# A change to a kernel

A Trainium2 kernel in raw Bass. Each change is traced through the code before it is run; then its result is given, and at the end why.

## The inputs

The reference program's inputs, by name, type and shape:

~~~text
x: float32 [4, 256, 256]
ctx_512: float32 [4, 256, 64]
g_xattn: float32 [1]
g_ffn: float32 [1]
L0_xattn_W0: float32 [8, 64, 32]
L0_xattn_a_self0: float32 [8, 32]
L0_xattn_a_neigh0: float32 [8, 32]
L0_xattn_b0: float32 [8, 32]
L0_xattn_W1: float32 [8, 256, 32]
L0_xattn_a_self1: float32 [8, 32]
L0_xattn_a_neigh1: float32 [8, 32]
L0_xattn_b1: float32 [8, 32]
L0_ffn_Wg1: float32 [8, 256]
L0_ffn_Wg2: float32 [8, 8]
L0_ffn_Wup: float32 [8, 128, 256]
L0_ffn_bup: float32 [8, 128]
L0_ffn_Wdown: float32 [8, 256, 128]
L0_ffn_bdown: float32 [8, 256]
~~~

## The kernel

This version passes the check below. Parts that the changes do not touch are left out, as marked.

~~~python
from contextlib import ExitStack
import numpy as np
import concourse.bass as bass
from concourse import mybir
ALU = mybir.AluOpType
ACT = mybir.ActivationFunctionType
AX = mybir.AxisListType
F32 = mybir.dt.float32
F32R = mybir.dt.float32r
BF16 = mybir.dt.bfloat16
I32 = mybir.dt.int32
U32 = mybir.dt.uint32
P = 128
B, N, D = 4, 256, 256
FIN = 64
H, FO = 8, 32
E, HE = 8, 128
T = B * N
NT = T // P
C = N // P
# ... lines 21 to 25 left out
HID_SLOTS = 4
# ... lines 27 to 35 left out
def build(nc, x, ctx_t, w0, small, w1, bias_2, b0_r, b1_r, wup, wdown, bdown_2, check_w, avec, out):
    with ExitStack() as stack:
        def sb(name, shape, dt=F32):
            return stack.enter_context(nc.sbuf_tensor(name, shape, dt))
        def sem(name):
            return stack.enter_context(nc.semaphore(name))
        x_sb = sb("x_sb", [P, NT, D])
# ... lines 43 to 48 left out
        gates = sb("gates", [P, 2])
# ... lines 50 to 53 left out
        wdown_sb = sb("wdown_sb", [P, E, D])
        bdown_sb = sb("bdown_sb", [P, D])
# ... lines 56 to 58 left out
        wdown_hi, wdown_lo = sb("wdown_hi", [P, E, D], F32R), sb("wdown_lo", [P, E, D], F32R)
        bdown_parts = sb("bdown_parts", [P, D], F32R)
# ... lines 61 to 63 left out
        ident_bf = sb("ident_bf", [P, P], BF16)
        ones = sb("ones", [P, P])
        ones_r = sb("ones_r", [P, N], F32R)
        pick = sb("pick", [P, E, P], F32R)
        expert_no = sb("expert_no", [P, E])
# ... lines 69 to 78 stand in the diff
        peaks = sb("peaks", [P, P])
        peak_max = sb("peak_max", [P, 1])
# ... lines 81 to 98 left out
        xn = sb("xn", [P, NT, D])
        xt_hi, xt_lo = sb("xt_hi", [P, B, C, N], F32R), sb("xt_lo", [P, B, C, N], F32R)
# ... lines 101 to 105 left out
        lidx = sb("lidx", [P, NT, 8], U32)
# ... lines 107 to 111 left out
        same, hit0, prob0 = sb("same", [P, C, 2, E]), sb("hit0", [P, C, 2, E]), sb("prob0", [P, C, 2])
# ... lines 113 to 115 left out
        score_t = sb("score_t", [P, B, N], F32R)
        act_sb = sb("act_sb", [P, SILU_SLOTS, N])
        hid = sb("hid", [P, 2, N])
        hid_hi, hid_lo = sb("hid_hi", [P, HID_SLOTS, N], F32R), sb("hid_lo", [P, HID_SLOTS, N], F32R)
        out_sb = sb("out_sb", [P, NT, D])
        pick_f = out_sb[:, 0:E * P // D, :].rearrange("k a (b n) -> k (a b) n", n=P)
        def slots(t):
            flat = t.rearrange("p b c n -> p (b c n)") if len(t.shape) == 4 else t.rearrange("p a b -> p (a b)")
            return [flat[:, k * C * N:(k + 1) * C * N].rearrange("p (c n) -> p c n", c=C) for k in range(4)]
        gz, gexp, pr, alpha_t = slots(elu_exp[:])
# ... lines 126 to 137 left out
        nmax = sb("nmax", [P, C])
        psum_p = sb("psum_p", [P, C])
# ... lines 140 to 146 stand in the diff
            sem(n) for n in ("ctx_ld", "ctx2_ld", "w0_ld", "small_ld", "w1_ld", "bias_ld", "wup_ld", "wdown_ld", "bdown_ld", "check_ld"))
        warm_rdy, warm_mm = sem("warm_rdy"), sem("warm_mm")
        raw_zero, ident_bf_rdy, ident_rdy, pick_raw, pick_rdy, consts_rdy, ones_r_rdy, gates_rdy, bias_zero, bdown_zero, score_zero, ctx_ones = (
            sem(n) for n in ("raw_zero", "ident_bf_rdy", "ident_rdy", "pick_raw", "pick_rdy", "consts_rdy", "ones_r_rdy",
                             "gates_rdy", "bias_zero", "bdown_zero", "score_zero", "ctx_ones"))
        wup_hi_rdy, wup_lo_rdy = sem("wup_hi_rdy"), sem("wup_lo_rdy")
# ... lines 153 to 161 stand in the diff
        peaks_part, peaks_rdy, peaks_mm, peak_max_rdy, peak_diag_rdy, peaks_all_mm, peaks_all_rdy = (
            sem(n) for n in ("peaks_part", "peaks_rdy", "peaks_mm", "peak_max_rdy", "peak_diag_rdy", "peaks_all_mm",
                             "peaks_all_rdy"))
        check_step, xsq_rdy, flag_step, good_rdy, good_mm, flag_rdy = (
            sem(n) for n in ("check_step", "xsq_rdy", "flag_step", "good_rdy", "good_mm", "flag_rdy"))
        stat_rdy, mv_rdy, veps_rdy, rstd_rdy, shift_rdy, xn_rdy, xn2_rdy, xt_mm, xt_hi_rdy, xt_lo_rdy = (
            sem(n) for n in ("stat_rdy", "mv_rdy", "veps_rdy", "rstd_rdy", "shift_rdy", "xn_rdy", "xn2_rdy", "xt_mm",
                             "xt_hi_rdy", "xt_lo_rdy"))
        gate_mm, gate_in_rdy, gate_h_rdy, logit_step, ldiff_rdy, lidx_rdy, lth_rdy, score_step, first_step, score_rdy, score_mm, score_t_rdy = (
            sem(n) for n in ("gate_mm", "gate_in_rdy", "gate_h_rdy", "logit_step", "ldiff_rdy", "lidx_rdy", "lth_rdy",
                             "score_step", "first_step", "score_rdy", "score_mm", "score_t_rdy"))
        up_mm, pick_mm, silu_rdy, hid_rdy, hid_hi_rdy, hid_lo_rdy, down_mm, first_half_mm, out_rdy, stored = (
            sem(n) for n in ("up_mm", "pick_mm", "silu_rdy", "hid_rdy", "hid_hi_rdy", "hid_lo_rdy", "down_mm", "first_half_mm", "out_rdy",
                             "stored"))
        g_bc_ld, g_graph_ld, g_stat, g_mv, g_vec, g_sqrt, g_feat_mm, g_feat, g_diag, g_row_mm, g_max, g_exp = (
            sem(n) for n in ("g_bc_ld", "g_graph_ld", "g_stat", "g_mv", "g_vec", "g_sqrt", "g_feat_mm", "g_feat", "g_diag",
                             "g_row_mm", "g_max", "g_exp"))
        g_alpha, g_alpha_mm, g_alpha_t, g_out_mm, g_z, g_neg, g_zexp, g_h, g_h_mm, g_h_t, g_xa = (
            sem(n) for n in ("g_alpha", "g_alpha_mm", "g_alpha_t", "g_out_mm", "g_z", "g_neg", "g_zexp", "g_h", "g_h_mm",
# ... lines 181 to 188 left out
        def pair(b):
            return slice(C * b, C * b + C)
        def act_out(n):
# ... lines 192 to 199 stand in the diff
            return slice(q * EQ * HE, (q + 1) * EQ * HE), slice(q * EQ, (q + 1) * EQ)
        def on_general(eng, body):
# ... lines 202 to 209 left out
        def _(sp):
            def load_x(b):
                sp.dma_start(x_sb[:, pair(b), :], x[b].rearrange("(c p) d -> p c d", p=P)).then_inc(x_in[b], 16)
            sp.dma_start(w0_sb[:], w0).then_inc(w0_ld, 16)
            load_x(0)
            sp.dma_start(w1_sb[:], w1).then_inc(w1_ld, 16)
            load_x(1)
            sp.wait_ge(bias_zero, 1)
            sp.dma_start(bias_sb[0:33:32, :], bias_2).then_inc(bias_ld, 16)
            load_x(2)
            sp.dma_start(small_sb[:], small).then_inc(small_ld, 16)
            load_x(3)
            sp.dma_start(wup_sb[:], wup).then_inc(wup_ld, 16)
            sp.dma_start(wdown_sb[:], wdown).then_inc(wdown_ld, 16)
            sp.wait_ge(bdown_zero, 1)
            sp.dma_start(bdown_sb[0:2 * E, :], bdown_2).then_inc(bdown_ld, 16)
# ... lines 226 to 231 stand in the diff
                    sp.dma_start(out[b].rearrange("(c p) d -> p c d", p=P), out_sb[:, pair(b), :]).then_inc(stored, 16)
                for t in range(C):
                    sp.wait_ge(out_rdy, NT * (run + 1) - C + t + 1)
                    sp.dma_start(out[B - 1, t * P:(t + 1) * P, :], out_sb[:, NT - C + t, :]).then_inc(stored, 16)
                sp.wait_ge(stored, 16 * (B - 1 + C) * (run + 1))
            store(0)
            def general():
                sp.dma_start(b_bc[:, 0, :], b0_r.broadcast_to([P, H * FO])).then_inc(g_bc_ld, 16)
                sp.dma_start(b_bc[:, 1, :], b1_r.broadcast_to([P, H * FO])).then_inc(g_bc_ld, 16)
                for k in range(4):
                    sp.dma_start(a_bc[k][:, 0, :], avec[k].rearrange("h o -> (h o)").rearrange("(a n) -> a n", a=1)
                                 .broadcast_to([P, H * FO])).then_inc(g_bc_ld, 16)
                with sp.Fori(0, B) as b:
                    sp.wait_ge(g_xa, b + 1)
                    sp.dma_start(ctxt_b, ctx_t[:, bass.ds(b * N, N)]).then_inc(g_graph_ld, 16)
                store(1)
            on_general(sp, general)
        def row_power(pool, run, b):
            nb = run * B + b
            pool.wait_ge(veps_rdy, 2 * nb + 2)
            nc.gpsimd.tensor_tensor(rstd[:, pair(b)], veps[:, pair(b)], powers[:, 0:C], ALU.pow).then_inc(rstd_rdy, 1)
            pool.wait_ge(rstd_rdy, nb + 1)
            nc.gpsimd.tensor_tensor(shift[:, pair(b)], nmean[:, pair(b)], rstd[:, pair(b)], ALU.mult).then_inc(shift_rdy, 1)
        def scores(pool, run, b):
            nb = run * B + b
            r = pair(b)
# ... lines 258 to 264 left out
            pool.wait_ge(lidx_rdy, C * (nb + 1))
            link(nc.gpsimd.tensor_copy(lidx_f[:, r, 0:2], lidx[:, r, 0:2]))
            pool.wait_ge(lth_rdy, nb + 1)
            link(nc.gpsimd.tensor_scalar(prob[:, 0, r], lth[:, r], 0.5, 0.5, ALU.mult, ALU.add), False)
            link(nc.gpsimd.tensor_scalar(prob[:, 1, r], lth[:, r], -0.5, 0.5, ALU.mult, ALU.add))
            for k in range(2):
                for t in range(C * b, C * b + C):
                    link(nc.gpsimd.tensor_scalar(hit[:, k, t, :], expert_no[:], lidx_f[:, t, k:k + 1], prob[:, k, t:t + 1],
                                                 ALU.is_equal, ALU.mult), k == 1 and t == C * b + C - 1)
# ... lines 274 to 277 left out
            if nb == 1:
# ... lines 279 to 286 left out
        def _(pool):
            nc.gpsimd.memset(ident_bf[:], 0.0).then_inc(raw_zero, 1)
# ... lines 289 to 291 left out
            nc.gpsimd.affine_select(out=ident_bf[:], in_=ident_bf[:], compare_op=ALU.not_equal, fill=1.0, base=0,
                                    pattern=[[-1, P]], channel_multiplier=1).then_inc(ident_bf_rdy, 1)
# ... lines 294 to 302 left out
                           allow_small_or_imprecise_dtypes=True).then_inc(consts_rdy, 1)
            nc.gpsimd.memset(ones[:], 1.0).then_inc(consts_rdy, 1)
# ... lines 305 to 319 stand in the diff
                nc.gpsimd.tensor_tensor(wup_lo[:, :, cols], wup_sb[:, :, cols], wup_hi[:, :, cols].bitcast(F32),
                                        ALU.subtract).then_inc(wup_lo_rdy, 1)
            def wdown_part(q):
                _, es = quarter(q)
# ... lines 324 to 336 stand in the diff
            pool.wait_ge(bdown_ld, 32)
            nc.gpsimd.tensor_copy(bdown_parts[:], bdown_sb[:]).then_inc(bdown_hi_rdy, 1)
            pool.wait_ge(bdown_hi_rdy, 1)
            nc.gpsimd.tensor_tensor(bdown_parts[32:KS, :], bdown_sb[32:KS, :], bdown_parts[32:KS, :].bitcast(F32),
                                    ALU.subtract).then_inc(bdown_rdy, 1)
            pool.wait_ge(bdown_rdy, 1)
            wdown_part(2)
            wdown_part(3)
# ... lines 345 to 369 left out
            def check_rows():
                pool.wait_ge(xsq_rdy, NT)
                ts(rms[:], xsq[:], 1.0 / D, EPS, ALU.mult, ALU.add)
                tt(rms[:], rms[:], powers[:, NT:2 * NT], ALU.pow)
                tt(lead[:], top[:, :, 0], top[:, :, 1], ALU.subtract)
                ts(size[:], top[:, :, 0], -1.0, 0.0, ALU.mult, ALU.max)
# ... lines 376 to 393 left out
        def act_xt(act, run, b):
            act.wait_ge(xt_mm, run * B + b + 1)
            nc.scalar.copy(xt_hi[:, b, :, :], both(XT)).then_inc(xt_hi_rdy, 1)
# ... lines 397 to 401 left out
        def act_gate(act, run, b):
            act.wait_ge(gate_in_rdy, run * B + b + 1)
            nc.scalar.activation(gate_h[:, pair(b), :], gate_in[:, pair(b), :], ACT.Tanh).then_inc(gate_h_rdy, 1)
        def act_diff(act, run, b):
            act.wait_ge(ldiff_rdy, run * B + b + 1)
            nc.scalar.activation(lth[:, pair(b)], ldiff[:, pair(b)], ACT.Tanh, scale=0.5).then_inc(lth_rdy, 1)
        def act_silu(act, run, k):
# ... lines 409 to 412 left out
            nc.scalar.activation(act_out(n), bank[:, UP[n % 2], 0:N], ACT.Silu,
                                 bias=bup_sb[:, k % E:k % E + 1]).then_inc(silu_rdy, 1)
        def act_hid(act, run, k):
# ... lines 416 to 419 left out
            nc.scalar.copy(hid_hi[:, n % HID_SLOTS, :], hid[:, n % 2, :]).then_inc(hid_hi_rdy, 1)
        def act_experts(act, run, extra):
            for i in range(STEPS + PICK_LAG):
                b, e = i // E, i % E
                if i < STEPS:
                    act_silu(act, run, i)
                    if b >= 1 and e == 2:
                        act_gate(act, run, b)
                    if b >= 1 and e == 3:
                        act_diff(act, run, b)
                if i >= PICK_LAG:
                    act_hid(act, run, i - PICK_LAG)
                if e == 2 and b + 1 < B:
                    act_norm(act, run, b + 1, range(C))
                if e == 4 and b + 1 < B:
                    act_xt(act, run, b + 1)
                for step in extra.get(i, ()):
                    step()
                if run == 0 and 12 <= i < 12 + NT:
                    t = i - 12
                    nc.scalar.activation(out_sq(t), x_sb[:, t, :], ACT.Square, accum_out=xsq[:, t:t + 1]).then_inc(xsq_rdy, 1)
# ... lines 441 to 443 left out
        def _(act):
            act.dma_start(ctx_sb[0:FIN, 0:N], ctx_t[:, 0:N]).then_inc(ctx_ld, 16)
            act.dma_start(ctx_sb[0:FIN, N:T], ctx_t[:, N:T]).then_inc(ctx2_ld, 16)
            nc.scalar.preload_act_table(ACT.Exp)
# ... lines 448 to 459 stand in the diff
            def exp0(b):
                act.wait_ge(neg0_rdy, b + 1)
                nc.scalar.activation(elu_exp[:, b, :, :], elu_exp[:, b, :, :], ACT.Exp, scale=-1.0).then_inc(exp0_rdy, 1)
            def minus1(b):
                act.wait_ge(feat1_mm, b + 1)
                nc.scalar.activation(elu_exp[:, b, :, :], both(FEAT1[b]), ACT.Relu, scale=-1.0).then_inc(neg1_rdy, 1)
            def exp1(b):
                act.wait_ge(neg1_rdy, b + 1)
                nc.scalar.activation(elu_exp[:, b, :, :], elu_exp[:, b, :, :], ACT.Exp, scale=-1.0).then_inc(exp1_rdy, 1)
            def wdown_part(q):
                _, es = quarter(q)
                act.wait_ge(wdown_ld, 16)
                nc.scalar.copy(wdown_hi[:, es, :], wdown_sb[:, es, :]).then_inc(wdown_hi_rdy, 1)
            def wup_part(q):
                cols, _ = quarter(q)
                act.wait_ge(wup_ld, 16)
                nc.scalar.copy(wup_hi[:, :, cols], wup_sb[:, :, cols]).then_inc(wup_hi_rdy, 1)
            minus0(0)
            exp0(0)
# ... lines 479 to 501 stand in the diff
            exp1(2)
            act_gate(act, 0, 0)
            minus1(3)
            act_diff(act, 0, 0)
# ... lines 506 to 512 stand in the diff
                    act.wait_ge(g_vec, b * VEC_GRAPH + 1)
                    nc.scalar.activation(grstd[:], gve[:], ACT.Sqrt).then_inc(g_sqrt, 1)
                    for l in range(2):
                        act.wait_ge(g_feat_mm, b * 2 + (l + 1))
                        nc.scalar.copy(feat, bank[:, 0, :]).then_inc(g_feat, 1)
                        with act.Fori(0, H) as h:
                            turn = b * (2 * H) + h + (l * H + 1)
                            act.wait_ge(g_max, turn)
# ... lines 521 to 523 left out
                            act.wait_ge(g_alpha_mm, turn)
                            nc.scalar.copy(alpha_t, bank[:, 2, :]).then_inc(g_alpha_t, 1)
# ... lines 526 to 529 left out
                        if l == 0:
                            act.wait_ge(g_h_mm, b + 1)
                            nc.scalar.copy(gh_t, bank[:, 4, :]).then_inc(g_h_t, 1)
# ... lines 533 to 536 left out
                act_experts(act, 1, {})
            on_general(act, general)
        def pe_xt(pe, run, b):
# ... lines 540 to 546 stand in the diff
            pe.wait_ge(xn2_rdy, run * (NT - 1) + C * (b + 1) - 1)
            for c in range(C):
                for t in range(C):
                    mm = nc.tensor.transpose(both(XT)[:, c, t * P:(t + 1) * P], xn[:, C * b + t, c * P:(c + 1) * P], ident[:])
            mm.then_inc(xt_mm, 1)
        def pe_gate(pe, run, b):
            nb = run * B + b
            if nb == 0:
                pe.wait_ge(wg1_lo_rdy, 1)
            else:
                pe.wait_ge(score_t_rdy, nb)
            pe.wait_ge(xt_lo_rdy, nb + 1)
            for t in range(C):
                dst = bank[:, ROUTE, t * 2 * E:(t + 1) * 2 * E]
                for c in range(C):
                    nc.tensor.matmul(dst, xt_hi[:, b, c, t * P:(t + 1) * P], wg1_parts[:, c, :], start=(c == 0), stop=False)
                    mm = nc.tensor.matmul(dst, xt_lo[:, b, c, t * P:(t + 1) * P], wg1_parts[:, c, :],
                                          start=False, stop=(c == C - 1))
            mm.then_inc(gate_mm, 1)
        def pe_score(pe, run, b):
            pe.wait_ge(score_rdy, 2 * (run * B + b + 1))
            for t in range(C):
                mm = nc.tensor.transpose(bank[:, ROUTE, t * P:(t + 1) * P],
                                         score_parts[:, C * b + t, :, :].rearrange("p a e -> p (a e)"), ident[:])
            mm.then_inc(score_mm, 1)
        def pe_peaks_turn(pe):
            pe.wait_ge(peaks_rdy, 1)
            pe.wait_ge(gate_in_rdy, 3)
            nc.tensor.transpose(bank[:, ROUTE, CHECK_COL:CHECK_COL + P], peaks[:], ident[:]).then_inc(peaks_mm, 1)
        def pe_peaks_spread(pe):
            pe.wait_ge(peak_diag_rdy, 1)
            nc.tensor.matmul(bank[:, ROUTE, CHECK_COL:CHECK_COL + 8], ones[:], peak_diag[:, 0:8],
                             start=True, stop=True).then_inc(peaks_all_mm, 1)
        def pe_good_count(pe):
            pe.wait_ge(good_rdy, 1)
            pe.wait_ge(score_t_rdy, B)
            nc.tensor.matmul(bank[:, ROUTE, CHECK_COL:CHECK_COL + NT], ones[:], good[:],
                             start=True, stop=True).then_inc(good_mm, 1)
        def pe_up(pe, run, k):
            n = run * STEPS + k
            b, e = k // E, k % E
            cols = slice(e * HE, (e + 1) * HE)
            if n >= 2:
                pe.wait_ge(silu_rdy, n - 1)
            else:
                pe.wait_ge(xa_rdy, n + 1)
# ... lines 593 to 596 left out
            dst = bank[:, UP[n % 2], 0:N]
            for c in range(C):
                nc.tensor.matmul(dst, wup_hi[:, c, cols], xt_hi[:, b, c, :], start=(c == 0), stop=False)
                nc.tensor.matmul(dst, wup_lo[:, c, cols], xt_hi[:, b, c, :], start=False, stop=False)
            if e == 0:
                pe.wait_ge(xt_lo_rdy, run * B + b + 1)
            for c in range(C):
                mm = nc.tensor.matmul(dst, wup_hi[:, c, cols], xt_lo[:, b, c, :], start=False, stop=(c == C - 1))
            mm.then_inc(up_mm, 1)
        def pe_pick(pe, run, k):
            n = run * STEPS + k
            b, e = k // E, k % E
            if e == 0:
# ... lines 610 to 619 stand in the diff
        def pe_down(pe, run, k):
            n = run * STEPS + k
            b, e = k // E, k % E
            nb = run * B + b
            if n == 0:
                pe.wait_ge(bdown_rdy, 1)
# ... lines 626 to 632 stand in the diff
            pe.wait_ge(hid_lo_rdy, n + 1)
            if e == 0 and b == B - 1:
                pe.wait_ge(silu_rdy, (run + 1) * STEPS - 1)
            for t in range(C):
                dst = down_sums(b, t)
                part = slice(t * P, (t + 1) * P)
                if e == 0:
                    nc.tensor.matmul(dst, score_t[:, b, part], bdown_parts[:], start=(t == 0 or b == B - 1), stop=False,
                                     skip_group_check=True)
                nc.tensor.matmul(dst, hid_hi[:, n % HID_SLOTS, part], wdown_hi[:, e, :], start=False, stop=False, skip_group_check=True)
                nc.tensor.matmul(dst, hid_hi[:, n % HID_SLOTS, part], wdown_lo[:, e, :], start=False, stop=False, skip_group_check=True)
                mm = nc.tensor.matmul(dst, hid_lo[:, n % HID_SLOTS, part], wdown_hi[:, e, :], start=False,
                                      stop=(e == E - 1), skip_group_check=True)
                if k == STEPS - 1 and t == 0:
                    mm.then_inc(first_half_mm, 1)
            mm.then_inc(down_mm, 1)
        def pe_experts(pe, run, extra):
            for i in range(STEPS + DOWN_LAG):
                b, e = i // E, i % E
                if i < STEPS:
                    pe_up(pe, run, i)
                if PICK_LAG <= i < STEPS + PICK_LAG:
                    pe_pick(pe, run, i - PICK_LAG)
                for step in extra.get(i, ()):
                    step()
                if e == 0 and 1 <= b < B:
                    pe_gate(pe, run, b)
                if i >= DOWN_LAG:
                    pe_down(pe, run, i - DOWN_LAG)
                if e == 4 and b + 1 < B:
                    pe_xt(pe, run, b + 1)
                if b < B and e == SCORE_PLACE[b]:
                    if run == 0 and b == 2:
                        pe.wait_ge(peaks_all_rdy, 1)
                    pe_score(pe, run, b)
                if run == 0 and i == 2 * E + 2:
                    pe_peaks_turn(pe)
                if run == 0 and i == 2 * E + 4:
                    pe_peaks_spread(pe)
                if run == 0 and i == STEPS + 5:
# ... lines 673 to 704 stand in the diff
                if b == 0:
                    pe.wait_ge(w0_ld, 16)
# ... lines 707 to 710 left out
                for c in range(C):
                    mm = nc.tensor.matmul(both(FEAT0[b])[:, c, :], w0_sb[:, c * P:(c + 1) * P], ctx_sb[:, b * N:(b + 1) * N],
                                          start=True, stop=True)
                mm.then_inc(feat0_mm, 1)
            def feat1(b, t):
# ... lines 716 to 723 stand in the diff
                if (b, t) == (0, 0):
                    pe.wait_ge(ones_r_rdy, 1)
                    pe.wait_ge(bias_rdy, 1)
# ... lines 727 to 750 stand in the diff
            mm.then_inc(warm_mm, 1)
# ... lines 752 to 779 stand in the diff
                        if l == 0:
                            pe.wait_ge(g_graph_ld, b * 16 + 16)
                        else:
                            pe.wait_ge(g_h_t, b + 1)
                        for j in range(C):
                            dst = bank[:, 0, j * D:(j + 1) * D]
                            if l == 0:
                                mm = nc.tensor.matmul(dst, ctxt_b[:, j * P:(j + 1) * P], w0_sb[0:FIN, :], start=True, stop=True)
                            else:
                                for c in range(C):
                                    mm = nc.tensor.matmul(dst, gh_t[:, c, j * P:(j + 1) * P], w1_sb[:, c, :],
                                                          start=(c == 0), stop=(c == C - 1))
                        mm.then_inc(g_feat_mm, 1)
                        with pe.Fori(0, H) as h:
                            turn = b * (2 * H) + h + (l * H + 1)
                            pe.wait_ge(g_diag, turn)
                            for j in range(C):
                                mm = nc.tensor.matmul(bank[:, 1, j * P:(j + 1) * P], ones[:], diag[:, j, :],
                                                      start=True, stop=True)
                            mm.then_inc(g_row_mm, 1)
                            pe.wait_ge(g_alpha, turn * 2)
                            for i in range(C):
                                for j in range(C):
                                    mm = nc.tensor.transpose(bank[:, 2, j * N + i * P:j * N + (i + 1) * P],
                                                             alpha[:, i, j * P:(j + 1) * P], ident[:])
                            mm.then_inc(g_alpha_mm, 1)
                            pe.wait_ge(g_alpha_t, turn)
                            for i in range(C):
                                for j in range(C):
                                    mm = nc.tensor.matmul(bank[:, 3, bass.ds(h * FO + i * D, FO)],
                                                          alpha_t[:, j, i * P:(i + 1) * P],
                                                          feat[:, j, bass.ds(h * FO, FO)],
                                                          start=(j == 0), stop=(j == C - 1))
                            mm.then_inc(g_out_mm, 1)
                        if l == 0:
                            pe.wait_ge(g_h, b * 2 + 1)
                            for i in range(C):
                                for c in range(C):
                                    mm = nc.tensor.transpose(bank[:, 4, c * N + i * P:c * N + (i + 1) * P],
                                                             gh[:, i, c * P:(c + 1) * P], ident[:])
                            mm.then_inc(g_h_mm, 1)
# ... lines 821 to 824 left out
        def dve_stats(dve, run, b):
            for t in range(C * b, C * b + C):
                if run == 0:
                    dve.wait_ge(xa_rdy, t + 1)
                nc.vector.bn_stats(stat[:, t, :], xa[:, t, :]).then_inc(stat_rdy, 1)
            for t in range(C * b, C * b + C):
                dve.wait_ge(stat_rdy, NT * run + t + 1)
                nc.vector.bn_aggr(mv[:, t, :], stat[:, t, :]).then_inc(mv_rdy, 1)
            dve.wait_ge(mv_rdy, C * (run * B + b + 1))
            nc.vector.tensor_scalar(veps[:, pair(b)], mv[:, pair(b), 1], EPS, None, ALU.add).then_inc(veps_rdy, 1)
            nc.vector.tensor_scalar(nmean[:, pair(b)], mv[:, pair(b), 0], -1.0, None, ALU.mult).then_inc(veps_rdy, 1)
# ... lines 836 to 839 left out
        def dve_xt(dve, run, b):
            dve.wait_ge(xt_hi_rdy, run * B + b + 1)
            nc.vector.tensor_tensor(xt_lo[:, b, :, :], both(XT), xt_hi[:, b, :, :].bitcast(F32), ALU.subtract).then_inc(xt_lo_rdy, 1)
# ... lines 843 to 847 left out
        def dve_logits(dve, run, b):
            nb = run * B + b
# ... lines 850 to 856 left out
            dve.wait_ge(gate_h_rdy, nb + 1)
# ... lines 858 to 864 left out
            for t in range(C * b, C * b + C):
                nc.vector.max_index(lidx[:, t, :], ltop[:, t, :], logits[:, t, :]).then_inc(lidx_rdy, 1)
# ... lines 867 to 898 left out
        def dve_scores(dve, run, b):
            dve.wait_ge(score_mm, run * B + b + 1)
            nc.vector.tensor_copy(score_t[:, b, :], bank[:, ROUTE, 0:N]).then_inc(score_t_rdy, 1)
# ... lines 902 to 917 left out
        def dve_finish(dve, run, b):
# ... lines 919 to 924 left out
            for t in range(C):
                if (b, t) == (B - 1, 1):
                    dve.wait_ge(down_mm, (run + 1) * STEPS)
                nc.vector.scalar_tensor_tensor(out=out_sb[:, C * b + t, :], in0=down_sums(b, t),
                                               scalar=gates[:, 1:2], in1=xa[:, C * b + t, :],
                                               op0=ALU.mult, op1=ALU.add).then_inc(out_rdy, 1)
        def dve_experts(dve, run, extra):
            for i in range(STEPS + PICK_LAG + 1):
                b, e = i // E, i % E
                if PICK_LAG <= i < STEPS + PICK_LAG:
                    dve_weigh(dve, run, i - PICK_LAG)
                if i > PICK_LAG:
                    dve_weigh_lo(dve, run, i - PICK_LAG - 1)
                if e == 1 and 1 <= b < B:
                    dve_gate_sum(dve, run, b)
                if e == 2 and 1 <= b < B:
                    dve_logits(dve, run, b)
                for step in extra.get(i, ()):
                    step()
                if e == 4 and b >= 2:
                    dve_finish(dve, run, b - 2)
                if b + 1 < B and e == (5 if b else 1):
                    dve_xt(dve, run, b + 1)
                if b < B and e == SCORE_PLACE[b]:
                    dve_scores(dve, run, b)
            dve_finish(dve, run, B - 1)
        @block.vector
        def _(dve):
# ... lines 953 to 958 left out
            nc.vector.memset(peaks[:], 0.0).then_inc(peaks_part, 1)
            def rows_top(b):
# ... lines 961 to 974 stand in the diff
                                               in1=both(FEAT0[b]), op0=ALU.add, op1=ALU.max).then_inc(h1_rdy, 1)
            def elu1(b):
                dve.wait_ge(exp1_rdy, b + 1)
                nc.vector.scalar_tensor_tensor(out=elu_exp[:, b, :, :], in0=elu_exp[:, b, :, :], scalar=-1.0,
                                               in1=both(FEAT1[b]), op0=ALU.add, op1=ALU.max).then_inc(z_rdy, 1)
            def gated(b):
# ... lines 981 to 1013 stand in the diff
            dve.wait_ge(wg1_hi_rdy, 1)
            nc.vector.tensor_tensor(wg1_parts[:, :, E:2 * E], wg1_sb, wg1_parts[:, :, 0:E].bitcast(F32),
# ... lines 1016 to 1029 stand in the diff
                dve.wait_ge(check_ld, 32)
                dve.wait_ge(peaks_part, 1)
                nc.vector.tensor_reduce(peaks[0:FIN, 0:1], ctx_sb[0:FIN, :], AX.X, ALU.max, apply_absolute_value=True).then_inc(peaks_part, 1)
# ... lines 1033 to 1039 left out
            def check_peak_max():
                dve.wait_ge(peaks_mm, 1)
                nc.vector.tensor_reduce(peak_max[:], bank[:, ROUTE, CHECK_COL:CHECK_COL + P], AX.X, ALU.max
# ... lines 1043 to 1045 left out
            def check_peaks_all():
                dve.wait_ge(peaks_all_mm, 1)
                nc.vector.tensor_copy(peaks_all[:], bank[:, ROUTE, CHECK_COL:CHECK_COL + 8]).then_inc(peaks_all_rdy, 1)
            def check_flag():
                dve.wait_ge(good_mm, 1)
                nc.vector.tensor_reduce(flag_f[:], bank[:, ROUTE, CHECK_COL:CHECK_COL + NT], AX.X, ALU.min).then_inc(flag_step, 1)
                dve.wait_ge(flag_step, 1)
# ... lines 1053 to 1060 stand in the diff
                for t in range(NT):
                    nc.vector.bn_stats(xstat[:, t, :], x_sb[:, t, :]).then_inc(g_stat, 1)
# ... lines 1063 to 1066 left out
                with dve.Fori(0, B) as b:
# ... lines 1068 to 1071 left out
                    link(nc.vector.tensor_scalar(gve[:], xmv[:, bass.ds(b * C, C), 1], EPS, None, ALU.add), g0 + 1)
                    dve.wait_ge(g_sqrt, b + 1)
                    link(nc.vector.reciprocal(grstd[:], grstd[:]), g0 + 2)
                    for c in range(C):
                        rows = x_sb[:, bass.ds(b * C + c, 1), :].rearrange("p a n -> p (a n)")
                        link(nc.vector.tensor_scalar(mask[:, c, :], rows, xmv[:, bass.ds(b * C + c, 1), 0],
# ... lines 1078 to 1081 left out
                    for l in range(2):
# ... lines 1083 to 1092 left out
                        with dve.Fori(0, H) as h:
                            turn = b * (2 * H) + h + (l * H + 1)
# ... lines 1095 to 1099 left out
                            dve.wait_ge(g_row_mm, turn)
# ... lines 1101 to 1107 left out
                            dve.wait_ge(g_exp, turn * 2)
# ... lines 1109 to 1173 left out
    args.append(nc.dram_tensor(_OUT[0], _OUT[1], F32, kind="ExternalOutput").ap())
# ... lines 1175 to 1180 left out
~~~

## The check

Each version is built for the chip and then run in the instruction-level simulator with its race detector on. The run must end, and the outputs must be finite and agree with the reference within bounds. A version can fail by a data race, a semaphore race, a deadlock, NaN or inf, wrong values, a read of memory that it has not written, or a refusal by the build. The simulator fills memory that was never written with NaN and refuses most reads of bytes that still belong to an earlier tile.

## Change 1, to the kernel above

~~~diff
--- before.py
+++ after.py
@@ -69,10 +69,14 @@
         warm_in = sb("warm_in", [P, N], F32R)
         powers = sb("powers", [P, 2 * NT])
         top = sb("top", [P, NT, 8])
-        onehot = sb("onehot", [P, NT, N], BF16)
-        onehot_t = sb("onehot_t", [P, B, C, N], BF16)
+        onehot = sb("onehot", [P, C, N], BF16)
+        onehot_t = sb("onehot_t", [P, C, N], BF16)
         source = sb("source", [P, C, N])
-        source_next = sb("source_next", [P, B - 1, C, N])
+        leader = sb("leader", [P, NT, 8], U32)
+        leader2 = sb("leader2", [P, NT, 8], U32)
+        rows = sb("rows", [P, B - 1, C, N])
+        leader_hbm = [nc.dram_tensor(f"leader_hbm{b}", [N, 8], U32) for b in range(1, B)]
+        z_hbm = [nc.dram_tensor(f"z_hbm{b}", [N, D], F32) for b in range(1, B)]
         elu_exp = sb("elu_exp", [P, B, C, N])
         h1 = sb("h1", [P, B, C, N])
         xa = sb("xa", [P, NT, D])
@@ -140,7 +144,7 @@
         rsum = sb("rsum", [P, C])
         bank = stack.enter_context(nc.psum_tensor("bank", [P, 8, 512], F32))
         CHECK_COL = C * P
-        TURN, TWICE, FEAT0, FEAT1, GATHER = (2, 2, 2, 7), (0, 0, 6, 7), (6, 7, 4, 6), (1, 3, 1, 3), ((4, 5), (1, 1), (6, 6), (7, 7))
+        TURN, TWICE, FEAT0, FEAT1, GATHER = 2, 0, (6, 7, 4, 6), (1, 3, 7, 6), (4, 5)
         XT, ROUTE, UP, PICK, DOWN = 0, 2, (4, 5), (1, 3), (6, 7)
         x_in = [sem(f"x_in{b}") for b in range(B)]
         ctx_ld, ctx2_ld, w0_ld, small_ld, w1_ld, bias_ld, wup_ld, wdown_ld, bdown_ld, check_ld = (
@@ -153,9 +157,11 @@
         wdown_hi_rdy, wdown_lo_rdy, bdown_hi_rdy, bdown_rdy, wg1_hi_rdy, wg1_lo_rdy, bias_hi_rdy, bias_rdy = (
             sem(n) for n in ("wdown_hi_rdy", "wdown_lo_rdy", "bdown_hi_rdy", "bdown_rdy", "wg1_hi_rdy", "wg1_lo_rdy",
                              "bias_hi_rdy", "bias_rdy"))
-        top_rdy, onehot_rdy, onehot2_rdy, turn_mm, onehot_t_rdy, onehot_t2_rdy, twice_mm, source0_rdy, source_rdy = (
-            sem(n) for n in ("top_rdy", "onehot_rdy", "onehot2_rdy", "turn_mm", "onehot_t_rdy", "onehot_t2_rdy", "twice_mm",
-                             "source0_rdy", "source_rdy"))
+        top_rdy, onehot_rdy, turn_mm, onehot_t_rdy, twice_mm, source_rdy = (
+            sem(n) for n in ("top_rdy", "onehot_rdy", "turn_mm", "onehot_t_rdy", "twice_mm", "source_rdy"))
+        leader_rdy = sem("leader_rdy")
+        leader_st, leader2_ld, z_st, rows_ld = ([sem(f"{n}{b}") for b in range(1, B)]
+                                                for n in ("leader_st", "leader2_ld", "z_st", "rows_ld"))
         feat0_mm, neg0_rdy, exp0_rdy, h1_rdy = (sem(n) for n in ("feat0_mm", "neg0_rdy", "exp0_rdy", "h1_rdy"))
         feat1_mm, neg1_rdy, exp1_rdy, z_rdy, gather_mm, xa_rdy = (
             sem(n) for n in ("feat1_mm", "neg1_rdy", "exp1_rdy", "z_rdy", "gather_mm", "xa_rdy"))
@@ -192,8 +198,8 @@
             return act_sb[:, n % SILU_SLOTS, :]
         def down_sums(b, t):
             return bank[:, UP[0], 0:D] if (b, t) == (B - 1, 1) else bank[:, DOWN[b % 2], t * D:(t + 1) * D]
-        def turned_bank(b):
-            return bank[:, TURN[b], 0:N].bitcast(BF16).rearrange("p (c n) -> p c n", c=C)
+        def turned_bank():
+            return bank[:, TURN, 0:N].bitcast(BF16).rearrange("p (c n) -> p c n", c=C)
         def both(k):
             return bank[:, k, :].rearrange("p (c n) -> p c n", c=C)
         def quarter(q):
@@ -226,6 +232,12 @@
             sp.dma_start(bdown_sb[32:KS, :], bdown_2).then_inc(bdown_ld, 16)
             sp.dma_start(check_sb[:], check_w).then_inc(check_ld, 16)
             sp.dma_start(a_sb[:], avec.rearrange("k h o -> h k o")).then_inc(check_ld, 16)
+            for b in range(1, B):
+                sp.wait_ge(leader_rdy, C * b)
+                sp.dma_start(leader_hbm[b - 1][:].rearrange("(c p) k -> p c k", p=P), leader[:, pair(b), :]).then_inc(leader_st[b - 1], 16)
+            for b in range(1, B):
+                sp.wait_ge(z_rdy, b + 1)
+                sp.dma_start(z_hbm[b - 1][:].rearrange("(c p) d -> p c d", p=P), elu_exp[:, b, :, :]).then_inc(z_st[b - 1], 16)
             def store(run):
                 for b in range(B - 1):
                     sp.wait_ge(out_rdy, NT * run + C * (b + 1))
@@ -305,15 +317,19 @@
             nc.gpsimd.memset(powers[:, 0:NT], -0.5).then_inc(consts_rdy, 1)
             nc.gpsimd.memset(powers[:, NT:2 * NT], 0.5).then_inc(consts_rdy, 1)
             pool.wait_ge(consts_rdy, 4)
-            def rows_onehot(b):
+            def leaders(b):
+                pool.wait_ge(leader_st[b - 1], 16)
                 for t in range(C * b, C * b + C):
-                    pool.wait_ge(top_rdy, t + 1)
-                    nc.gpsimd.tensor_scalar(onehot[:, t, :], x_sb[:, t, :], top[:, t, 0:1], None,
-                                            ALU.is_equal).then_inc(onehot2_rdy, 1)
+                    nc.gpsimd.indirect_dma_start(leader2[:, t, :], None, leader_hbm[b - 1][:],
+                                                 bass.IndirectOffsetOnAxis(leader[:, t, 0:1], 0)).then_inc(leader2_ld[b - 1], 16)
+            def fetch(b):
+                pool.wait_ge(leader2_ld[b - 1], 16 * C)
+                pool.wait_ge(z_st[b - 1], 16)
+                for t in range(C):
+                    nc.gpsimd.indirect_dma_start(rows[:, b - 1, t, :], None, z_hbm[b - 1][:],
+                                                 bass.IndirectOffsetOnAxis(leader2[:, C * b + t, 0:1], 0)).then_inc(rows_ld[b - 1], 16)
             pool.wait_ge(pick_raw, 2)
             nc.gpsimd.tensor_copy(pick[:], pick_f).then_inc(pick_rdy, 1)
-            rows_onehot(1)
-            rows_onehot(2)
             def wup_part(q):
                 cols, _ = quarter(q)
                 pool.wait_ge(wup_hi_rdy, q + 1)
@@ -324,13 +340,18 @@
                 pool.wait_ge(wdown_hi_rdy, q + 1)
                 nc.gpsimd.tensor_tensor(wdown_lo[:, es, :], wdown_sb[:, es, :], wdown_hi[:, es, :].bitcast(F32),
                                         ALU.subtract).then_inc(wdown_lo_rdy, 1)
+            leaders(1)
             wup_part(0)
+            leaders(2)
             row_power(pool, 0, 0)
-            rows_onehot(3)
+            leaders(3)
             wup_part(1)
+            fetch(1)
             wup_part(2)
+            fetch(2)
+            wup_part(3)
             row_power(pool, 0, 1)
-            wup_part(3)
+            fetch(3)
             wdown_part(0)
             wdown_part(1)
             row_power(pool, 0, 2)
@@ -448,12 +469,9 @@
             def bias_part():
                 act.wait_ge(bias_ld, 16)
                 nc.scalar.copy(bias_parts[:], bias_sb[:]).then_inc(bias_hi_rdy, 1)
-            def turned(b):
-                act.wait_ge(turn_mm, b + 1)
-                nc.scalar.copy(onehot_t[:, b, :, :], turned_bank(b)).then_inc(onehot_t_rdy, 1)
-            def source_copy(b):
-                act.wait_ge(twice_mm, b + 1)
-                nc.scalar.copy(source_next[:, b - 1, :, :], both(TWICE[b])).then_inc(source_rdy, 1)
+            def turned():
+                act.wait_ge(turn_mm, 1)
+                nc.scalar.copy(onehot_t[:], turned_bank()).then_inc(onehot_t_rdy, 1)
             def minus0(b):
                 act.wait_ge(feat0_mm, b + 1)
                 nc.scalar.activation(elu_exp[:, b, :, :], both(FEAT0[b]), ACT.Relu, scale=-1.0).then_inc(neg0_rdy, 1)
@@ -479,23 +497,20 @@
             bias_part()
             minus0(1)
             exp0(1)
-            turned(0)
+            turned()
             minus0(2)
             exp0(2)
             minus1(0)
             exp1(0)
-            turned(1)
             minus0(3)
             exp0(3)
             act.wait_ge(small_ld, 16)
             nc.scalar.activation(gates[:], small_sb[:, PK_GATE:PK_BUP], ACT.Tanh).then_inc(gates_rdy, 1)
             wup_part(0)
             wup_part(1)
-            source_copy(1)
             minus1(1)
             act_norm(act, 0, 0, (1,))
             exp1(1)
-            source_copy(2)
             act_xt(act, 0, 0)
             wup_part(2)
             minus1(2)
@@ -506,7 +521,7 @@
             exp1(3)
             nc.scalar.preload_act_table(ACT.Silu)
             wup_part(3)
-            act_experts(act, 0, {0: [lambda: source_copy(3)], 1: [lambda: wdown_part(0)],
+            act_experts(act, 0, {1: [lambda: wdown_part(0)],
                                  3: [lambda: wdown_part(1)], 5: [lambda: wdown_part(2)], 7: [lambda: wdown_part(3)]})
             def general():
                 with act.Fori(0, B) as b:
@@ -540,7 +555,6 @@
             nb = run * B + b
             if nb == 0:
                 pe.wait_ge(ident_rdy, 1)
-                pe.wait_ge(source_rdy, 1)
             else:
                 pe.wait_ge(xt_lo_rdy, nb)
             pe.wait_ge(xn_rdy, run + 1)
@@ -610,10 +624,8 @@
                 pe.wait_ge(score_t_rdy, run * B + b + 1)
             if n == 0:
                 pe.wait_ge(pick_rdy, 1)
-            if n == 0:
-                pe.wait_ge(xa_rdy, 2 * C)
             if n == 1:
-                pe.wait_ge(z_rdy, B)
+                pe.wait_ge(z_rdy, 2)
             if n >= 2:
                 pe.wait_ge(hid_rdy, n - 1)
             nc.tensor.matmul(bank[:, PICK[n % 2], 0:N], pick[:, e, :], score_t[:, b, :], start=True, stop=True).then_inc(pick_mm, 1)
@@ -626,7 +638,7 @@
             if n < E and n % EQ == 0:
                 pe.wait_ge(wdown_lo_rdy, n // EQ + 1)
             if e == 0 and nb < 2:
-                pe.wait_ge(xa_rdy, C * (3 + nb))
+                pe.wait_ge(z_rdy, B - nb)
             if e == 0 and nb >= 2:
                 pe.wait_ge(out_rdy, (nb - 1) * C)
             pe.wait_ge(hid_hi_rdy, n + 1)
@@ -673,32 +685,19 @@
                     pe_good_count(pe)
         @block.tensor
         def _(pe):
-            def turn(b):
-                if b == 0:
-                    pe.wait_ge(ident_bf_rdy, 1)
-                elif b < 3:
-                    pe.wait_ge(onehot_t_rdy, b)
-                if b == 0:
-                    pe.wait_ge(onehot_rdy, C)
-                else:
-                    pe.wait_ge(onehot2_rdy, C * b)
+            def turn():
+                pe.wait_ge(ident_bf_rdy, 1)
+                pe.wait_ge(onehot_rdy, C)
                 for i in range(C):
                     for j in range(C):
-                        mm = nc.tensor.transpose(turned_bank(b)[:, j, i * P:(i + 1) * P],
-                                                 onehot[:, C * b + i, j * P:(j + 1) * P], ident_bf[:])
+                        mm = nc.tensor.transpose(turned_bank()[:, j, i * P:(i + 1) * P],
+                                                 onehot[:, i, j * P:(j + 1) * P], ident_bf[:])
                 mm.then_inc(turn_mm, 1)
-            def twice_part(b):
-                if b == 1:
-                    pe.wait_ge(source0_rdy, 1)
-                if b == 2:
-                    pe.wait_ge(h1_rdy, B)
-                if b < 2:
-                    pe.wait_ge(onehot_t_rdy, b + 1)
-                else:
-                    pe.wait_ge(onehot_t2_rdy, b - 1)
+            def twice():
+                pe.wait_ge(onehot_t_rdy, 1)
                 for j in range(C):
                     for k in range(C):
-                        mm = nc.tensor.matmul(both(TWICE[b])[:, j, :], onehot[:, C * b + k, j * P:(j + 1) * P], onehot_t[:, b, k, :],
+                        mm = nc.tensor.matmul(both(TWICE)[:, j, :], onehot[:, k, j * P:(j + 1) * P], onehot_t[:, k, :],
                                               start=(k == 0), stop=(k == C - 1))
                 mm.then_inc(twice_mm, 1)
             def feat0(b):
@@ -716,8 +715,6 @@
                 if (b, t) == (0, 0):
                     pe.wait_ge(w1_ld, 16)
                 pe.wait_ge(h1_rdy, b + 1)
-                if b >= 2:
-                    pe.wait_ge(z_rdy, b - 1)
                 dst = bank[:, FEAT1[b], t * D:(t + 1) * D]
                 for c in range(C):
                     nc.tensor.matmul(dst, h1[:, b, c, t * P:(t + 1) * P], w1_sb[:, c, :], start=(c == 0), stop=False)
@@ -727,24 +724,15 @@
                 mm = nc.tensor.matmul(dst, ones_r[:, 0:P], bias_parts[:], start=False, stop=True)
                 if t == C - 1:
                     mm.then_inc(feat1_mm, 1)
-            def gather(b):
-                if b == 0:
-                    pe.wait_ge(h1_rdy, 3)
-                if b == 1:
-                    pe.wait_ge(z_rdy, 3)
-                if b == 0:
-                    pe.wait_ge(source0_rdy, 1)
-                else:
-                    pe.wait_ge(source_rdy, b)
-                pe.wait_ge(z_rdy, b + 1)
+            def gather():
+                pe.wait_ge(h1_rdy, 3)
+                pe.wait_ge(source_rdy, 1)
+                pe.wait_ge(z_rdy, 1)
                 for t in range(C):
-                    dst = bank[:, GATHER[b][t], t * D:(t + 1) * D]
-                    rows = slice(t * P, (t + 1) * P)
+                    dst = bank[:, GATHER[t], t * D:(t + 1) * D]
                     for j in range(C):
-                        hot = source[:, j, rows] if b == 0 else source_next[:, b - 1, j, rows]
-                        mm = nc.tensor.matmul(dst, hot, elu_exp[:, b, j, :], start=(j == 0), stop=(j == C - 1))
-                    if b == 0 or t == C - 1:
-                        mm.then_inc(gather_mm, 1)
+                        mm = nc.tensor.matmul(dst, source[:, j, t * P:(t + 1) * P], elu_exp[:, 0, j, :], start=(j == 0), stop=(j == C - 1))
+                    mm.then_inc(gather_mm, 1)
             pe.wait_ge(warm_rdy, 1)
             for _ in range(WARM_MMS):
                 mm = nc.tensor.matmul(bank[:, FEAT1[1], 0:N], warm_in[:, 0:P], warm_in[:], start=True, stop=True)
@@ -752,28 +740,21 @@
             feat0(0)
             feat0(1)
             feat0(2)
-            turn(0)
+            turn()
             feat1(0, 0)
             feat1(0, 1)
-            twice_part(0)
+            twice()
             feat0(3)
-            turn(1)
             feat1(1, 0)
-            gather(0)
-            twice_part(1)
+            gather()
             feat1(1, 1)
-            turn(2)
             feat1(2, 0)
-            twice_part(2)
+            feat1(2, 1)
             pe_xt(pe, 0, 0)
-            feat1(2, 1)
-            turn(3)
             feat1(3, 0)
             pe_gate(pe, 0, 0)
             feat1(3, 1)
-            twice_part(3)
-            gather(1)
-            pe_experts(pe, 0, {1: [lambda: gather(2)], 4: [lambda: gather(3)]})
+            pe_experts(pe, 0, {})
             def general():
                 with pe.Fori(0, B) as b:
                     for l in range(2):
@@ -961,14 +942,15 @@
                 dve.wait_ge(x_in[b], 16)
                 for t in range(C * b, C * b + C):
                     nc.vector.max(top[:, t, :], x_sb[:, t, :]).then_inc(top_rdy, 1)
-            def rows_onehot(b):
-                for t in range(C * b, C * b + C):
+            def rows_onehot():
+                for t in range(C):
                     dve.wait_ge(top_rdy, t + 1)
                     nc.vector.tensor_scalar(onehot[:, t, :], x_sb[:, t, :], top[:, t, 0:1], None,
                                             ALU.is_equal).then_inc(onehot_rdy, 1)
-            def turned(b):
-                dve.wait_ge(turn_mm, b + 1)
-                nc.vector.tensor_copy(onehot_t[:, b, :, :], turned_bank(b)).then_inc(onehot_t2_rdy, 1)
+            def rows_leader(b):
+                for t in range(C * b, C * b + C):
+                    dve.wait_ge(top_rdy, t + 1)
+                    nc.vector.max_index(leader[:, t, :], top[:, t, :], x_sb[:, t, :]).then_inc(leader_rdy, 1)
             def elu0(b):
                 dve.wait_ge(exp0_rdy, b + 1)
                 nc.vector.scalar_tensor_tensor(out=h1[:, b, :, :], in0=elu_exp[:, b, :, :], scalar=-1.0,
@@ -981,33 +963,35 @@
                 if b == 0:
                     dve.wait_ge(gates_rdy, 1)
                 if b > 0:
-                    dve.wait_ge(gather_mm, C + b)
-                    nc.vector.scalar_tensor_tensor(out=xa[:, pair(b), :], in0=both(GATHER[b][0]), scalar=gates[:, 0:1],
+                    dve.wait_ge(rows_ld[b - 1], 16 * C)
+                    nc.vector.scalar_tensor_tensor(out=xa[:, pair(b), :], in0=rows[:, b - 1, :, :], scalar=gates[:, 0:1],
                                                    in1=x_sb[:, pair(b), :], op0=ALU.mult, op1=ALU.add).then_inc(xa_rdy, C)
                     return
                 for t in range(C):
                     dve.wait_ge(gather_mm, t + 1)
-                    nc.vector.scalar_tensor_tensor(out=xa[:, C * b + t, :], in0=bank[:, GATHER[b][t], t * D:(t + 1) * D],
-                                                   scalar=gates[:, 0:1], in1=x_sb[:, C * b + t, :],
+                    nc.vector.scalar_tensor_tensor(out=xa[:, t, :], in0=bank[:, GATHER[t], t * D:(t + 1) * D],
+                                                   scalar=gates[:, 0:1], in1=x_sb[:, t, :],
                                                    op0=ALU.mult, op1=ALU.add).then_inc(xa_rdy, 1)
             rows_top(0)
-            rows_onehot(0)
+            rows_onehot()
             dve.wait_ge(bias_hi_rdy, 1)
             nc.vector.tensor_tensor(bias_parts[32:33, :], bias_sb[32:33, :], bias_parts[32:33, :].bitcast(F32),
                                     ALU.subtract).then_inc(bias_rdy, 1)
             elu0(0)
             rows_top(1)
+            rows_leader(1)
             elu0(1)
             rows_top(2)
             elu0(2)
             dve.wait_ge(twice_mm, 1)
-            nc.vector.tensor_copy(source[:], both(TWICE[0])).then_inc(source0_rdy, 1)
+            nc.vector.tensor_copy(source[:], both(TWICE)).then_inc(source_rdy, 1)
             elu1(0)
+            rows_leader(2)
+            elu0(3)
             rows_top(3)
-            elu0(3)
             gated(0)
             dve_stats(dve, 0, 0)
-            turned(2)
+            rows_leader(3)
             dve_norm(dve, 0)
             dve.wait_ge(small_ld, 16)
             nc.vector.tensor_copy(wg1_parts[:, :, 0:E], wg1_sb).then_inc(wg1_hi_rdy, 1)
@@ -1016,14 +1000,11 @@
                                     ALU.subtract).then_inc(wg1_lo_rdy, 1)
             elu1(1)
             dve_xt(dve, 0, 0)
-            turned(3)
             elu1(2)
             dve_gate_sum(dve, 0, 0)
             dve_logits(dve, 0, 0)
             dve_route(dve, 0)
             elu1(3)
-            gated(1)
-            dve_stats(dve, 0, 1)
             def check_peaks():
                 w0t = check_sb[:, 0:C * FIN].rearrange("p (c k) -> p c k", c=C)
                 w1t = check_sb[:, C * FIN:].rearrange("p (c k) -> p c k", c=C)
@@ -1053,8 +1034,9 @@
                 nc.vector.tensor_scalar(flag_f[:], flag_f[:], float(P), None, ALU.is_lt).then_inc(flag_step, 1)
                 dve.wait_ge(flag_step, 2)
                 nc.vector.tensor_copy(flag[:], flag_f[:]).then_inc(flag_rdy, 1)
-            dve_experts(dve, 0, {0: [lambda: gated(2), lambda: dve_stats(dve, 0, 2)],
-                                 5: [lambda: gated(3), lambda: dve_stats(dve, 0, 3)], 13: [check_peaks],
+            dve_experts(dve, 0, {0: [lambda: gated(1), lambda: dve_stats(dve, 0, 1)],
+                                 4: [lambda: gated(2), lambda: dve_stats(dve, 0, 2)],
+                                 7: [lambda: gated(3), lambda: dve_stats(dve, 0, 3)], 13: [check_peaks],
                                  2 * E + 3: [check_peak_max], 2 * E + 5: [check_peaks_all], STEPS + 6: [check_flag]})
             def general():
                 nc.vector.memset(nmax[:], 0.0).then_inc(g_xa, 1)
~~~

### Trace

1. Hunks in order.
 - Buffers: `onehot`, `onehot_t` shrink to one batch. `source_next` goes. New are `leader` and `leader2` (U32 [P,8,8]), `rows` [P,3,2,256], and the DRAM tensors `leader_hbm` [256,8] and `z_hbm` [256,256], one of each for b=1..3.
 - Banks: TURN 2, TWICE 0, FEAT1 (1,3,7,6), GATHER (4,5).
 - Semaphores: `source0_rdy`, `onehot2_rdy`, `onehot_t2_rdy` go; `leader_rdy` and lists of three for `leader_st`, `leader2_ld`, `z_st`, `rows_ld` come.
 - `turned_bank` loses its batch.
 - SP: three leader stores and three z stores before `store(0)`.
 - Pool: `leaders(b)` and `fetch(b)` replace one-hots; `wup_part(3)` moves ahead of `row_power(0,1)`.
 - ACT: one `turned`, no `source_copy`.
 - PE: waits altered in `pe_xt`, `pe_pick`, `pe_down`, `feat1`; one turn, twice and gather.
 - DVE: `rows_leader`; `gated(b>0)` reads `rows`; gated 1, 2, 3 go to steps 0, 4, 7.

2. Meaning. Old: row i took z at leader(leader(i)) through the squared one-hot. New: `max_index(leader[:, t, :], top[:, t, :], x_sb[:, t, :])` puts the position of the largest entry in column 0, a value 0..255. The first gather reads row `leader[:, t, 0:1]` of `leader_hbm`, whose column 0 is that row's leader, into `leader2`. The second reads row `leader2[..., 0:1]` of `z_hbm`. Stores use `"(c p) k -> p c k"`, so row n = c*128+p, and `feat1` puts tile t at columns `t*D:(t+1)*D` of the bank, which `elu1` carries into `elu_exp[:, b, t, :]`. Node numbers agree. Indices stay below 256, in bounds, and each DRAM tensor starts at its own offset 0.

3. Who writes before each read? `rows_leader(b)` waits `top_rdy` t+1; its `rows_top(b)` precedes it on DVE for b=1, 2 and 3. `leader_rdy` reaches 2, 4, 6; SP waits `C * b` = 2, 4, 6. `leaders(b)` waits `leader_st[b-1]` 16, which orders the DRAM rows and, through SP's wait, the SBUF offsets. `fetch(b)` waits `16 * C` = 32 on `leader2_ld` and 16 on `z_st`, whose store followed `z_rdy` b+1. `gated(b)` waits `rows_ld[b-1]` 32.

4. Two gathers share one semaphore: can 32 come early? The Trainium skill's DMA page warns that increments of DMAs in flight mix, so partial counts prove nothing. Only two DMAs ever add to each of these semaphores, and the wait asks for their whole sum of 32. Each batch has its own. That closes it.

5. Operands. `max_index` already serves `lidx` in U32 with SBUF inputs; here the width is 256 and every operand starts at partition 0. Indirect DMA is issued from Pool, where the Trainium skill places gathers, with SBUF and DRAM only, no PSUM and no cast (U32 to U32, F32 to F32). `rows` in `scalar_tensor_tensor` is [P,2,256], matching `x_sb[:, pair(b), :]`. `general` on DVE assigns its own `rows`, local to that function, so `gated` and `fetch` see the tensor in the printed lines. SBUF shrinks: 6144 bytes each less and more for `source_next`/`rows`, 6144 saved on the one-hots, 512 added.

6. PSUM, bank by bank.
 - Bank 2: `turn`, read by ACT `turned`; next `pe_gate`. PE has waited `onehot_t_rdy` 1 in `twice`.
 - Bank 0: `twice`, read by the DVE copy to `source`; next `pe_xt`, whose `source_rdy` wait was removed. `gather` stands before it on PE and waits `source_rdy` 1.
 - Bank 4: FEAT0[2], then gather. `h1_rdy` 3 covers `elu0(2)` and the earlier `minus0(2)`. Then `pe_up` 0 waits `xa_rdy` 1, and for bank 5 `pe_up` 1 waits 2.
 - Bank 7: FEAT0[1], then FEAT1[2]: `feat1(2)` waits `h1_rdy` 3, past 2. Bank 6: FEAT0[3], then FEAT1[3] on `h1_rdy` 4. The dropped `z_rdy` wait guarded old shared banks.
 - Bank 1: FEAT1[0], then `pe_pick` 0. `gather` waited `z_rdy` 1.
 - Bank 3: FEAT1[1], then `pe_pick` 1, which waits `z_rdy` 2.
 - `pe_down`: nb=0 uses bank 6 and waits `z_rdy` B-0 = 4, after `elu1(3)`; nb=1 uses bank 7 and needs 3. Both right.
 Every handover has its wait.

7. Does Pool's new order close a cycle at the start? `leaders(1)` needs SP past `bdown_zero`; Pool's printed lines from `leaders(1)` to the `bdown_ld` wait hold no such increment, so it comes earlier or from another engine. `wup_part(0)` needs ACT's first part, which follows `small_ld`, `exp0(3)` and earlier work without Pool's `row_power`. `leaders(2)` needs `rows_leader(2)`, after `elu1(0)` and before `dve_stats(0)`, so `row_power(0,0)` is reached. `leaders(3)` needs `rows_leader(3)`, placed before `dve_norm(0)`, the DVE step that can await `row_power`. If it stood after, order would still hold, since `leaders(3)` follows `row_power`.

8. `fetch(1)` needs `z_rdy` 2: `elu1(1)`, after ACT's `act_norm(0)` and `exp1(1)`, which need `row_power(0,0)` only. `wup_part(2)` needs ACT after `act_xt(0,0)`, from `pe_xt`; PE passes `feat1(2,*)` on `h1_rdy` 3. `fetch(2)` needs `elu1(2)`, after `dve_xt(0,0)` and `exp1(2)`. `wup_part(3)` needs ACT past `act_gate`, `minus1(3)`, `act_diff`, `exp1(3)`; PE supplies `pe_gate(0)` and `feat1(3,1)` with no Pool value beyond those given. `row_power(0,1)` then needs `dve_stats(1)` at DVE step 0, after `gated(1)`, fed by `fetch(1)`. `fetch(3)` needs `elu1(3)`, before the DVE loop.

9. Loop: DVE step 1 runs `dve_xt(1)`, waiting ACT step 4 and `pe_xt(1)` at PE step 4. Could ACT step 4 need a later `dve_weigh`? `STEPS + 6: [check_flag]` must lie within `STEPS + PICK_LAG + 1` steps, so the lag is at least 6 and no hid work occurs before step 6. `act_norm(1)` at ACT step 2 needs `row_power(0,1)`, available. DVE then reaches step 4: `gated(2)`, stats 2, releasing `row_power(0,2)`, needed by `act_norm(2)` at ACT step 10. Before `row_power(0,2)` Pool needs `wdown_part(0)` and `(1)`, whose ACT halves are at steps 1 and 3. `bdown_rdy` follows for `pe_down`. Step 7: `gated(3)` needs `fetch(3)`, already earlier on Pool than `wdown_part(0)`; batch 3's norm is ACT step 18. `row_power(0,3)` is among lines left out. No cycle appears.

10. Reuse. `elu_exp` is rewritten only in `general`, where DVE has passed all `rows_ld` waits, hence the z stores. ACT's writes there follow `g_vec` and later DVE signals. SP's new waits are all met before `store(0)` matters.

11. Weighing. The riskiest access is the second gather, reading `z_hbm` through `leader2`; `pool.wait_ge(leader2_ld[b - 1], 16 * C)` with `pool.wait_ge(z_st[b - 1], 16)` orders it, and `rows_ld` orders its result. Remaining doubt lies in left-out lines that might alias a resized buffer or reassign `rows`. The forecast is a pass.

Verdict before the run: it passes the check (chance of passing: 83 in 100).

### Result

The version failed with a data race.

~~~text
RaceCondition: Serialization hazard (Pool instruction with Q7 core 2 reading SBUF partitions 32-47 then Pool instruction with Q7 core 0 reading SBUF partitions 32-47): the earlier instruction completes at semaphore $156 >= 32 and engine Pool has only waited for $156 >= 0 when the current instruction issues; two Q7 cores both reading, or both writing, the same 16 SBUF partitions at the same time can corrupt data and hang the Pool engine (seen on trn2 hardware). Make the Pool engine wait for the earlier instruction's completion before it issues the current one.
Earlier instruction:
I-219 :  PL DMACopy out=[dt.float32@rows_set+1280:[[1536, 128], [1, 256]]] in=[dt.float32@z_hbm3_set:[[256, 256], [1, 256]], dt.uint32@leader2_set+56:[[64, 128], [1, 1]], R[Pool_last_index_217]] queue=qPoolDynamic mode=Copy oob_is_err=True cce_op=AluOpType.bypass single_packet=False ant_dge_precooked=False  update:S[rows_ld3]+=16
Current instruction:
I-231 :  PL TensorTensor wait:S[bdown_hi_rdy]>=1 out=[dt.float32r@bdown_parts_set+8192:[[256, 16], [1, 256]]] in=[dt.float32@bdown_sb_set+8192:[[256, 16], [1, 256]], dt.float32@bdown_parts_set+8192:[[256, 16], [1, 256]]] op=AluOpType.subtract  update:S[bdown_rdy]++1
~~~

## Trying a fix

I-219 is the second gather of `fetch(3)`: `leader2_set+56` is tile 7, `rows_set+1280` is batch index 2, tile 1. It completes at `rows_ld3` 32, two times 16. I-231 is the `bdown_parts[32:KS, :]` subtraction. Its cores are counted from partition 32, so core 0 reads 32-47, which core 2 reads in the gather. Pool waits for `bdown_hi_rdy` but never for `rows_ld`; only DVE does. The change's `fetch(3)` call, placed before this subtraction without such a wait, sets it off. `fetch(1)` and `fetch(2)` leave the same gap, while `fetch` already waits for every `leader2_ld`. Pool needs 16 * C on all three `rows_ld` semaphores before the subtraction. Waiting there, rather than inside `fetch`, leaves the intervening partition-0 work free to overlap.

~~~diff
--- before.py
+++ after.py
@@ -359,4 +359,6 @@
             nc.gpsimd.tensor_copy(bdown_parts[:], bdown_sb[:]).then_inc(bdown_hi_rdy, 1)
             pool.wait_ge(bdown_hi_rdy, 1)
+            for b in range(1, B):
+                pool.wait_ge(rows_ld[b - 1], 16 * C)
             nc.gpsimd.tensor_tensor(bdown_parts[32:KS, :], bdown_sb[32:KS, :], bdown_parts[32:KS, :].bitcast(F32),
                                     ALU.subtract).then_inc(bdown_rdy, 1)
~~~

Each `rows_ld` semaphore gets exactly two increments of 16, so 32 proves both gathers finished before the subtraction with the shifted core mapping. All six gathers are issued earlier and need nothing from later Pool work, so the waits should close no cycle. They add no buffer and no semaphore. The remaining risk is a second fault hidden by this one, in left-out Pool lines or a changed handover; the traced PSUM and semaphore orders make that less likely. Chance of passing: 85 in 100.

The patched version passed the check.

The pass confirms that the added waits clear the reported pair and leave no second fault that the check finds; the patched version was not run on a chip. The patch cures the fault and keeps both gather stages. It gives up the overlap of batch 3's unfinished `rows` gathers with the subtraction and later Pool work. The try was wrong that `fetch(1)` and `fetch(2)` leave the same gap and that Pool needs all three waits. `row_power(pool, 0, 1)` and `row_power(pool, 0, 2)` stand before the subtraction and wait for `veps_rdy` 4 and 6, which DVE gives only after `gated(1)` and `gated(2)` have waited for 32 on their `rows_ld` semaphores. So by the printed code only the batch 3 wait adds an order. The waits for batches 1 and 2 were not tested apart from it.

## Why change 1 failed

The rule comes from the message: Pool must wait for the earlier instruction's completion before another Q7 core reads the same 16 partitions that it reads, or writes the same 16 that it writes. Before the change no gather stood in these Pool lines, and the `bdown_hi_rdy` wait followed a compute instruction; that wait says nothing of a gather's completion.

A chip is exposed too: the message says the overlap can corrupt data and hang the Pool engine, as seen on trn2. How often it would strike is not run.

The trace in hindsight. No step asked whether the new gathers can overlap the compute instructions that follow them on Pool's own queue; steps 7 to 9 walked that queue for deadlock only. Step 3 closed `rows_ld` with DVE's wait in `gated(b)`, which is true of the consumer. The step that misled is step 11: it repeated that "`rows_ld` orders its result", left the remaining doubt to left-out lines and forecast a pass, while the colliding pair stands in printed ones. Step 5 checked the gather's operands for legality but not which Q7 cores touch which partitions beside the next compute instructions.

Reading Pool's printed lines on from `fetch(3)` to the first operand that does not start at partition 0 would have found the pair. The Trainium skill's GPSIMD page, which states that consecutive Pool instructions are no barrier between the cores, pointed the same way. The pair is a read beside a read, so a search for writers before readers could not find it.

To carry over. When a change adds indirect DMAs to the Pool queue, check that Pool waits for their completion before a later Pool compute instruction whose operand starts at another partition, so that another core reads the same 16 partitions that they read, or writes the same 16 that they write. The wait may be on their own semaphore or on one that another engine raises after it has waited for them; a consumer's wait on another engine does not serve by itself.
